# A change to a kernel

A Trainium2 kernel in raw Bass. Each change is traced through the code before it is run; then its result is given, and at the end why.

## The inputs

From the reference program:

~~~python
kernel_name = 'mk_flamingo_gated_d1_seqx_r4_95a286'
~~~

The reference program's inputs, by name, type and shape:

~~~text
x: float32 [8, 512, 256]
ctx_1024: float32 [8, 512, 256]
g_xattn: float32 [1]
g_ffn: float32 [1]
L0_xattn_Wq: float32 [256, 256]
L0_xattn_bq: float32 [256]
L0_xattn_Wk: float32 [256, 256]
L0_xattn_bk: float32 [256]
L0_xattn_Wv: float32 [256, 256]
L0_xattn_bv: float32 [256]
L0_xattn_Wo: float32 [256, 256]
L0_xattn_bo: float32 [256]
L0_ffn_clip_x: float32 [1]
L0_ffn_clip_down: float32 [1]
L0_ffn_w_gate: float32 [704, 256]
L0_ffn_w_up: float32 [704, 256]
L0_ffn_w_down: float32 [256, 704]
~~~

## The kernel

This version passes the check below. Parts that the changes do not touch are left out, as marked.

~~~python
from contextlib import ExitStack
import numpy as np
import concourse.bass as bass
from concourse import mybir
F32 = mybir.dt.float32
BF16 = mybir.dt.bfloat16
I16 = mybir.dt.int16
ALU = mybir.AluOpType
ACT = mybir.ActivationFunctionType
AX = mybir.AxisListType
B, S, D = 8, 512, 256
H, HD = 16, 16
INNER = 704
P = 128
NT = B * S // P
TPB = S // P
KC = D // P
# ... lines 18 to 26 left out
EPS = 1e-5
QMAX = 127.0
MAGIC = 12582912.0
SCALE = HD ** -0.5
NI = INNER // P
REST = INNER - NI * P
NIC = NI + 1
NROW = 2 * NIC + KC * NIC * P // D
PAIRS = NT // 8
SLOTS = 2 * NI + 1
DMA = 16
def over_batches(eng, body, count, peel_last, peel_first=1):
    for b in range(peel_first):
        body(b)
    with eng.Fori(peel_first, count - 1 if peel_last else count) as b:
        body(b)
    if peel_last:
        body(count - 1)
def wait_if(eng, sem, value):
    if not isinstance(value, int) or value > 0:
        eng.wait_ge(sem, value)
def is_first(b):
    return isinstance(b, int) and b == 0
def beyond_second(b):
    return not isinstance(b, int) or b >= 2
def is_last(b):
    return isinstance(b, int) and b == B - 1
def build(nc, a, scratch, out_dram):
    top = ExitStack()
    with top:
        def sb(stack, name, shape, dt=F32):
            return stack.enter_context(nc.sbuf_tensor(name, shape, dt))
        def ps(stack, name, shape, dt=F32):
            return stack.enter_context(nc.psum_tensor(name, shape, dt))
        def sem(name):
            return top.enter_context(nc.semaphore(name))
        X = sb(top, "X", [P, NT, D])
# ... lines 64 to 71 stand in the diff
        onesf = sb(top, "onesf", [P, P])
        gates = sb(top, "gates", [P, 4])
        tanhg = sb(top, "tanhg", [P, 2])
        clipe = sb(top, "clipe", [P, 2])
        clips = sb(top, "clips", [P, 2])
        bo_b = sb(top, "bo_b", [P, D])
        wf = sb(top, "wf", [P, NROW, D])
        wfq = sb(top, "wfq", [P, NROW, D], BF16)
        wd = wf[:, 2 * NIC:NROW, :].rearrange("p r n -> p (r n)").rearrange("p (c n) -> p c n", c=KC)
        wdq = wfq[:, 2 * NIC:NROW, :].rearrange("p r n -> p (r n)").rearrange("p (c n) -> p c n", c=KC)
        wmax = sb(top, "wmax", [P, NROW])
        wscale = sb(top, "wscale", [P, NROW])
        winv = sb(top, "winv", [P, NROW])
        WD = NROW - KC
        wgT = sb(top, "wgT", [P, KC, NIC * P], BF16)
        wuT = sb(top, "wuT", [P, KC, NIC * P], BF16)
# ... lines 88 to 106 stand in the diff
                      [(mean[:, cols], tmp[0][:], half, ALU.mult),
                       (tmp[3][:], tmp[1][:], quarter, ALU.mult),
                       (tmp[4][:], tmp[2][:], per, ALU.mult)],
# ... lines 110 to 126 stand in the diff
        wo_raw = sb(mid, "wo_raw", [P, KC, D])
        bv_col = sb(mid, "bv_col", [P, KC])
        bv_rep = sb(mid, "bv_rep", [P, KC, P])
        bo_raw = sb(mid, "bo_raw", [P, D])
        q6 = [sb(mid, f"q6_{g}", [ROWS + MROWS, HPU, S], BF16) for g in range(UPB)]
        k6 = [sb(mid, f"k6_{g}", [ROWS + MROWS, HPU, S], BF16) for g in range(UPB)]
        parts = sb(mid, "parts", [P, 4, 3, S], BF16)
        unit_in = [sem(f"unit_in{g}") for g in range(UPB)]
        NLOAD = 2 * NTERM * DMA
        def load_unit(sp, b, g, which=(0, 1)):
            both = ((k6[g], TERMS_K, 2), (q6[g], TERMS_Q, 0))
            for dst, terms, c0 in (both[w] for w in which):
                for t, n in enumerate(terms):
                    src = scratch[n, c0 + g // 2, (g % 2) * 64:(g % 2) * 64 + 64, bass.ds(b * S, S)]
                    sp.dma_start(dst[t * HD:(t + 1) * HD, :, :], src.rearrange("(h d) t -> d h t", d=HD)).then_inc(unit_in[g], DMA)
        work = sb(mid, "work", [P, 4, 2, S])
        bias = sb(mid, "bias", [P, 4])
        cs = sb(mid, "cs", [P, 2, S])
        stA = ExitStack()
# ... lines 146 to 154 stand in the diff
        v_ps = ps(psA, "v_ps", [P, TPB, D])
        k_ps = ps(psA, "k_ps", [P, 2, S])
        bias_in = sem("bias_in")
        x0_in = sem("x0_in")
# ... lines 159 to 162 left out
        gate_in = sem("gate_in")
        late_in = sem("late_in")
        const_ready = sem("const_ready")
# ... lines 166 to 172 stand in the diff
        xnT_ready = sem("xnT_ready")
        v_ready = sem("v_ready")
        v_kept = sem("v_kept")
        qk_ready = sem("qk_ready")
# ... lines 177 to 183 stand in the diff
        stored = [sem(f"stored{i}") for i in range(4)]
        NSTORE = 3 * DMA
        def rope(dve, b, i):
# ... lines 187 to 192 stand in the diff
            o = i + 1 - 2 * h
            nc.vector.scalar_tensor_tensor(work[:, i, 1, :], src[:, 1 - h, :], bias[:, o:o + 1], cs[:, 1, :], ALU.add, ALU.mult).then_inc(rot_ready, 1)
        def rope_sum(eng, ns, b, i):
# ... lines 196 to 220 stand in the diff
        CONSTS = 5
        with nc.Block() as block:
            @block.sync
            def _(sp):
                ctx_v = a["ctxT"].rearrange("(c p) t -> p c t", p=P)
                x_v = a["x"].rearrange("(t p) d -> p t d", p=P)
# ... lines 227 to 252 stand in the diff
                sp.dma_start(wv[:], a["wvT"].rearrange("(c p) n -> p c n", p=P)).then_inc(v_in, DMA)
# ... lines 254 to 263 stand in the diff
                        sp.dma_start(wf[lo:lo + REST, row + NI, :], a[name][NI * P:INNER, :]).then_inc(late_in, DMA)
                wd_v = a["w_down"].rearrange("(c p) n -> p c n", p=P)
                sp.dma_start(wd[:, :, 0:INNER], wd_v).then_inc(late_in, DMA)
                sp.dma_start(wd[:, :, INNER:NIC * P], wd_v[:, :, NI * P:INNER]).then_inc(late_in, DMA)
# ... lines 268 to 291 stand in the diff
                    pe.wait_ge(xn_ready, TPB * (b + 1))
                    for c in range(KC):
                        if not is_first(b):
                            pe.wait_ge(xnT_ready, KC * (b - 1) + c + 1)
                        for t in range(TPB):
                            last = nc.tensor.transpose(xT_ps[:, c, t * P:(t + 1) * P], xn[:, t, c * P:(c + 1) * P], ident[:])
                        last.then_inc(xT_ready, 1)
                    if is_first(b):
                        pe.wait_ge(v_in, DMA)
                    for j in range(2):
                        if not is_first(b):
# ... lines 303 to 309 stand in the diff
                    else:
                        pe.wait_ge(rot_ready, 4 * (b - 1) + 4)
                    for m in range(2):
                        for c in range(KC):
                            if m == 0:
# ... lines 315 to 321 stand in the diff
                    act.wait_ge(shift_ready, b + 1)
                    wait_if(act, xT_ready, KC * b)
# ... lines 324 to 330 stand in the diff
                            mid_part(act, b - 1, i)
                        for i in (2, 3):
                            hi_part(act, b - 1, i)
                    for c in range(KC):
                        act.wait_ge(xT_ready, KC * b + c + 1)
                        if c == 0:
                            wait_if(act, qk_ready, 2 * b)
                        nc.scalar.activation(xnT[:, c, :], xT_ps[:, c, :], ACT.Copy).then_inc(xnT_ready, 1)
                    if not is_first(b):
                        for i in (2, 3):
                            mid_part(act, b - 1, i)
                    for j in range(2):
                        act.wait_ge(v_ready, 2 * b + j + 1)
                        nc.scalar.activation(V[:, bass.ds(TPB * b + 2 * j, 2), :], v_ps[:, 2 * j:2 * j + 2, :], ACT.Copy).then_inc(v_kept, 1)
                    for i in (0, 1):
                        hi_part(act, b, i)
                    if not is_last(b):
                        normalise(b + 1)
                normalise(0)
                over_batches(act, body, B, True, 2)
                act.wait_ge(gate_in, DMA)
                nc.scalar.activation(tanhg[:], gates[:, 0:2], ACT.Tanh).then_inc(tanh_ready, 1)
                nc.scalar.activation(clipe[:], gates[:, 2:4], ACT.Exp, scale=-1.0).then_inc(tanh_ready, 1)
            @block.vector
# ... lines 355 to 362 stand in the diff
                        for i in (2, 3):
# ... lines 364 to 407 stand in the diff
                    nc.gpsimd.memset(ln_const[:, i, :], value).then_inc(ln_const_ready, 1)
                for m, value in ((ident, 0.0), (identb, 0.0), (onesf, 1.0)):
                    nc.gpsimd.memset(m[:], value).then_inc(const_ready, 1)
                pool.wait_ge(const_ready, 3)
# ... lines 412 to 424 stand in the diff
        prob = [sb(stB, f"prob{i}", [P, HPU, S]) for i in range(2)]
        v_u = [sb(stB, f"v_u{i}", [P, TPB, HPU, 32]) for i in range(2)]
        negm = [sb(stB, f"negm{i}", [P, HPU * TPB]) for i in range(2)]
        msplit = [sb(stB, f"msplit{i}", [P, 2, HPU * TPB], BF16) for i in range(2)]
        mrow = [sb(stB, f"mrow{i}", [2 * HPU * TPB, P], BF16) for i in range(2)]
        oT = sb(stB, "oT", [P, S])
        recip = sb(stB, "recip", [P, TPB, HPU])
        attn = sb(stB, "attn", [P, TPB, D])
        attnT = sb(stB, "attnT", [P, 2, 2, KC, P])
        diag = sb(stB, "diag", [P, KC, P])
# ... lines 435 to 463 left out
        w_int = sem("w_int")
        wT_ready = sem("wT_ready")
        wT_kept = sem("wT_kept")
        diag_ready = sem("diag_ready")
# ... lines 468 to 470 left out
        woT_ready = sem("woT_ready")
# ... lines 472 to 476 left out
        def wait_bank_read(eng, read, u, i):
            n = 16 * u + i
            back = {0: 4, 1: 2, 2: 4, 15: 2}.get(i, 3)
            if not isinstance(n, int) or n >= back:
                eng.wait_ge(read, n - back + 1)
# ... lines 482 to 486 left out
        with nc.Block() as block:
            @block.sync
            def _(sp):
                def max_rows(n, g):
                    sp.wait_ge(mrow_ready, n + 1)
                    for i in range(MROWS):
                        sp.dma_start(q6[g][ROWS + i:ROWS + i + 1, :, :].rearrange("o h (t p) -> o (h t) p", p=P),
                                     mrow[g % 2][i * HPU * TPB:(i + 1) * HPU * TPB, :]).then_inc(mrow_in[g], DMA)
                def body(b):
                    for g in range(UPB):
                        u = UPB * b + g
                        nb, ng = (b + 1, g - 1) if g else (b, 3)
                        if not (is_last(b) and g):
                            if not (is_first(b) and g == 0):
                                sp.wait_ge(st_ready, 16 * u)
                            load_unit(sp, nb, ng)
                        if not (is_last(b) and g == 3):
                            max_rows(u + 1, (g + 1) % UPB)
# ... lines 505 to 508 left out
                for i in range(4):
                    sp.wait_ge(stored[i], B * NSTORE)
                over_batches(sp, body, B, True)
            @block.tensor
            def _(pe):
# ... lines 514 to 551 left out
                def weight_transpose(n):
                    pe.wait_ge(w_int, 1)
# ... lines 554 to 558 left out
                def down_scales():
                    pe.wait_ge(diag_ready, KC)
# ... lines 561 to 578 left out
                def attn_transpose(b, hf):
# ... lines 580 to 588 left out
                    for t in range(2):
                        for c in range(KC):
                            at = (2 * t + c) * P
                            last = nc.tensor.transpose(dst[:, at:at + P], attn[:, 2 * hf + t, c * P:(c + 1) * P], ident[:])
                    last.then_inc(atT_ready, 1)
                def project(b, hf):
# ... lines 595 to 603 left out
                    pe.wait_ge(woT_ready, 1)
# ... lines 605 to 609 left out
                def body(b):
                    for g in range(UPB):
                        u = UPB * b + g
                        mb, mg = (b, g + 2) if g < 2 else (b + 1, g - 2)
                        ahead = not (is_last(b) and g >= 2)
# ... lines 615 to 661 left out
            def _(act):
                def exps(b, g, kt, hs):
                    s = TPB * (UPB * b + g) + kt
                    for h in hs:
# ... lines 666 to 668 left out
                        nc.scalar.activation(prob[kt % 2][:, h, :], st_ps[bank(HPU * kt + h)][:], ACT.Exp, scale=SCALE).then_inc(exp_done, 1)
                def take_max(b, g):
                    act.wait_ge(maxT_ready, UPB * b + g + 2)
                    nc.scalar.activation(mrow[(g + 1) % 2][:], misc_ps[0:2 * HPU * TPB, 0:P // 2].bitcast(BF16), ACT.Copy).then_inc(mrow_ready, 1)
                def take_out(b, g):
# ... lines 674 to 677 left out
                    nc.scalar.activation(oT[:], pv_ps[:], ACT.Copy).then_inc(oT_ready, 1)
                def take_attn(b, hf):
                    act.wait_ge(atT_ready, 2 * (b - 1) + hf + 1)
                    src = mx_ps[0] if is_tail(b) and hf else misc_ps
                    nc.scalar.activation(attnT[:, hf].rearrange("p t c q -> p (t c q)"), src[:], ACT.Copy).then_inc(attnT_ready, 1)
                def body(b):
                    for g in range(UPB):
                        for kt in range(TPB):
                            if kt == 1 and not (is_first(b) and g == 0):
                                take_out(b, g)
                            exps(b, g, kt, (0, 1))
                            if kt == 1 and not (is_last(b) and g == 3):
                                take_max(b, g)
                            if kt >= 2 and g == 1 and not is_first(b):
                                take_attn(b, kt - 2)
                            exps(b, g, kt, (2, 3))
# ... lines 694 to 706 left out
            def _(dve):
                def maxima(b, g, h, qts):
                    for qt in qts:
                        n = 16 * (UPB * b + g) + 4 * h + qt
                        dve.wait_ge(mx_ready, n + 1)
                        nc.vector.tensor_reduce(negm[g % 2][:, h * TPB + qt:h * TPB + qt + 1], mx_ps[bank(TPB * h + qt)][:], op=ALU.max,
                                                axis=AX.X, negate=True).then_inc(mx_read, 1)
# ... lines 714 to 723 left out
                def residual(b, hf):
# ... lines 725 to 728 left out
                    nc.vector.tensor_tensor(xt, src.rearrange("p (t d) -> p t d", t=2), xt, ALU.add).then_inc(x1_ready, 1)
                def x1_statistics(b, hf):
                    dve.wait_ge(x1_ready, 2 * (b - 1) + hf + 1)
                    for t in range(2):
                        T = TPB * (b - 1) + 2 * hf + t
                        nc.vector.bn_stats(stats[:, bass.ds(T, 1), :].rearrange("p o s -> p (o s)"),
                                           X[:, bass.ds(T, 1), :].rearrange("p o d -> p (o d)")).then_inc(stats_ready[1], 1)
                def x1_normalise(b):
                    dve.wait_ge(ln_ready[1], b + 1)
                    for t in range(TPB):
                        T = TPB * b + t
                        nc.vector.tensor_scalar(V[:, bass.ds(T, 1), :].rearrange("p o d -> p (o d)"), X[:, bass.ds(T, 1), :].rearrange("p o d -> p (o d)"),
                                                mean[:, bass.ds(T, 1)], rstd[:, bass.ds(T, 1)], ALU.subtract, ALU.mult).then_inc(xn_done, 1)
# ... lines 742 to 744 left out
                def body(b):
                    for g in range(UPB):
                        mb, mg = (b, g + 2) if g < 2 else (b + 1, g - 2)
                        ahead = not (is_last(b) and g >= 2)
                        for kt in range(TPB):
                            if ahead:
                                maxima(mb, mg, kt, (0, 1))
                            if kt == 0 and not (is_first(b) and g < 2):
                                normalise(b, g)
                            if kt == 2 and g >= 2 and not is_first(b):
                                residual(b, g - 2)
                            if ahead:
                                maxima(mb, mg, kt, (2, 3))
                            if kt == 3 and g >= 2 and not is_first(b):
                                x1_statistics(b, g - 2)
                            if g == 1 and kt == 2 and beyond_second(b):
                                x1_largest(b - 2)
                            if is_first(b):
                                weight_maxima(TPB * g + kt)
                            if is_last(b) and g >= 2 and 4 * (g - 2) + kt < NWT:
                                keep_weights(4 * (g - 2) + kt)
                            if is_last(b) and g == 3 and kt == 1:
                                dve.wait_ge(ds_ready, 1)
                                nc.vector.tensor_scalar(dscale[:], mx_ps[1][:, 0:D], tanhg[:, 1:2], None, ALU.mult).then_inc(ds_read, 1)
                pieces = [(wgT[:].rearrange("p c (i q) -> p (c i) q", q=P), 0, 12), (wuT[:].rearrange("p c (i q) -> p (c i) q", q=P), 12, 24),
                          (wdT[:].rearrange("p i (c q) -> p (i c) q", q=P), 24, 36)]
                def weight_maxima(n):
                    if n == 0:
                        dve.wait_ge(late_in, 11 * DMA)
                    if n < 12:
                        nc.vector.tensor_reduce(wmax[:, n:n + 1], wf[:, n, :], op=ALU.max, axis=AX.X, apply_absolute_value=True).then_inc(w_step, 1)
                    elif n < 12 + KC:
                        i = n - 12
                        nc.vector.tensor_reduce(wmax[:, WD + i:WD + i + 1], wd[:, i, 0:INNER], op=ALU.max, axis=AX.X,
                                                apply_absolute_value=True).then_inc(w_step, 1)
                    elif n == 14:
                        dve.wait_ge(w_step, 2 * NIC + KC)
                        for lo, hi in ((0, 2 * NIC), (WD, NROW)):
                            last = nc.vector.tensor_scalar(wscale[:, lo:hi], wmax[:, lo:hi], 1.0 / QMAX, None, ALU.mult)
                        last.then_inc(w_step, 1)
                        dve.wait_ge(tanh_ready, 2)
                        nc.vector.tensor_scalar(clips[:], clipe[:], 1.0, QMAX, ALU.add, ALU.mult).then_inc(clip_step, 1)
                    else:
                        dve.wait_ge(w_step, 2 * NIC + KC + 1)
                        for lo, hi in ((0, 2 * NIC), (WD, NROW)):
                            last = nc.vector.reciprocal(winv[:, lo:hi], wscale[:, lo:hi])
                        last.then_inc(w_step, 1)
                        dve.wait_ge(clip_step, 1)
                        nc.vector.reciprocal(clips[:], clips[:])
                def keep_weights(n):
                    dve.wait_ge(wT_ready, n + 1)
                    for dst, lo, hi in pieces:
                        s0, s1 = max(lo, 8 * n), min(hi, 8 * n + 8)
# ... lines 798 to 812 stand in the diff
                    maxima(0, 1, h, range(TPB))
                dve.wait_ge(bo_ready, 1)
                nc.vector.tensor_scalar(bo_b[:], bo_b[:], tanhg[:, 0:1], None, ALU.mult).then_inc(bo_ready, 1)
                body(0)
                body(1)
                with dve.Fori(2, B - 1) as b:
# ... lines 819 to 827 left out
                ln_moments(nc.vector, dve, 1, B - 1)
                x1_normalise(B - 1)
                x1_largest(B - 1)
            @block.gpsimd
            def _(pool):
# ... lines 833 to 840 stand in the diff
                pool.wait_ge(v_blank, 2)
                for i in range(2):
                    nc.gpsimd.memset(v_u[i][:, :, :, HD:HD + 1], 1.0).then_inc(v_blank, 1)
                def split_max(b, g):
                    u = UPB * b + g
                    pool.wait_ge(mx_read, 16 * u + 16)
                    if not (is_first(b) and g < 2):
                        pool.wait_ge(maxT_ready, u - 1)
                    nc.gpsimd.tensor_tensor(msplit[g % 2][:, 0, :], negm[g % 2][:], onesf[:, 0:HPU * TPB], ALU.mult).then_inc(msplit_step, 1)
                    pool.wait_ge(msplit_step, u + 1)
                    nc.gpsimd.tensor_tensor(msplit[g % 2][:, 1, :], negm[g % 2][:], msplit[g % 2][:, 0, :], ALU.subtract).then_inc(msplit_ready, 1)
                def unit_values(b, g):
                    u = UPB * b + g
                    if not (is_first(b) and g < 2):
# ... lines 855 to 866 stand in the diff
                            x1_normalise(b - 2)
                        if g == 2:
                            for t in range(TPB):
                                xt = X[:, bass.ds(TPB * b + t, 1), :].rearrange("p o d -> p (o d)")
                                last = nc.gpsimd.tensor_tensor(xt, xt, bo_b[:], ALU.add)
                            last.then_inc(xb_ready, 1)
                def x1_normalise(b):
                    pool.wait_ge(ln_ready[1], b + 1)
                    tiles = bass.ds(TPB * b, TPB)
                    m, s = (v[:, tiles].unsqueeze(2).broadcast_to([P, TPB, D]) for v in (mean, rstd))
                    nc.gpsimd.tensor_tensor(V[:, tiles, :], X[:, tiles, :], m, ALU.subtract).then_inc(xn_step, 1)
                    pool.wait_ge(xn_step, b + 1)
                    nc.gpsimd.tensor_tensor(V[:, tiles, :], V[:, tiles, :], s, ALU.mult).then_inc(xn_done, TPB)
                pool.wait_ge(v_blank, 4)
                unit_values(0, 0)
# ... lines 882 to 898 stand in the diff
                body(B - 1)
                ln_moments(nc.gpsimd, pool, 1, B - 2)
                for b in (B - 2, B - 1):
                    ln_power(pool, 1, b)
# ... lines 903 to 968 left out
        def wait_product(eng, p, s):
            if s in BY_POOL:
                eng.wait_ge(hg_ready, NPOOL * p + BY_POOL.index(s) + 1)
            else:
                eng.wait_ge(hv_ready, NDVE * p + sum(t not in BY_POOL for t in range(s + 1)))
# ... lines 974 to 986 left out
        with nc.Block() as block:
            @block.tensor
            def _(pe):
                def spread(n):
                    pe.wait_ge(amax_ready, n + 1)
                    nc.tensor.transpose(spread_ps, amax[:, n:n + 1].broadcast_to([P, P]), ident[:]).then_inc(spread_ready, 1)
# ... lines 993 to 1055 left out
            def _(act):
                def body(p):
                    for s, (ck, c) in enumerate(SLOT):
                        act.wait_ge(gu_ready, SLOTS * p + s + 1)
                        up, us = ring_user(p, s, UR)
                        if not no_slot(up):
                            wait_product(act, up, us)
                        nc.scalar.activation(sil[s % UR], g_ps[s % GR], ACT.Silu, scale=gscale[:, c:c + 1]).then_inc(sil_ready, 1)
                        if s in BY_POOL:
                            j = BY_POOL.index(s)
                            bp, bj = ring_user(p, j, UBR, NPOOL)
                            if not no_slot(bp):
                                act.wait_ge(hg_ready, NPOOL * bp + bj + 1)
                            nc.scalar.activation(upb[j % UBR], u_ps[s % UR], ACT.Copy, scale=gscale[:, NIC + c:NIC + c + 1]).then_inc(upb_ready, 1)
                        if s == 7 and not last_pair(p):
                            keep_chunk(p + 1)
                def keep_chunk(p):
                    act.wait_ge(xqT_ready, 2 * p + 1)
                    nc.scalar.activation(xqT[0], xqT_ps, ACT.Copy).then_inc(xqT_kept[0], 1)
# ... lines 1075 to 1115 left out
                def body(p):
                    for s, (ck, c) in enumerate(SLOT):
                        if s not in BY_POOL:
                            n = SLOTS * p + s
                            dve.wait_ge(sil_ready, n + 1)
                            nc.vector.scalar_tensor_tensor(hst[:, bass.ds(n, 1), :].rearrange("p o t -> p (o t)"), u_ps[s % UR],
                                                           gscale[:, NIC + c:NIC + c + 1], sil[s % UR], ALU.mult, ALU.mult).then_inc(hv_ready, 1)
                        if s in LARGEST:
                            back, j = LARGEST[s]
                            if not no_slot(p - back):
                                largest(p - back, j)
                        if s == 2:
                            keep_chunk(p)
                        if not last_pair(p):
                            if s == 3:
                                clip_x(p + 1, 0)
                            if s == 7:
                                clip_x(p + 1, 1)
# ... lines 1134 to 1231 left out
~~~

## The check

Each version is built for the chip and then run in the instruction-level simulator with its race detector on. The run must end, and the outputs must be finite and agree with the reference within bounds. A version can fail by a data race, a semaphore race, a deadlock, NaN or inf, wrong values, a read of memory that it has not written, or a refusal by the build. The simulator fills memory that was never written with NaN and refuses most reads of bytes that still belong to an earlier tile.

## Change 1, to the kernel above

~~~diff
--- before.py
+++ after.py
@@ -64,8 +64,6 @@
         V = sb(top, "V", [P, NT, D])
         stats = sb(top, "stats", [P, NT, 6])
         mean = sb(top, "mean", [P, NT])
-        negmean = sb(top, "negmean", [P, NT])
-        shift = sb(top, "shift", [P, NT])
         rstd = sb(top, "rstd", [P, NT])
         ident = sb(top, "ident", [P, P])
         identb = sb(top, "identb", [P, P], BF16)
@@ -88,19 +86,19 @@
         wdT = sb(top, "wdT", [P, NIC, D], BF16)
         xmax = sb(top, "xmax", [P, B])
         dscale = sb(top, "dscale", [P, D])
-        LN_CONST = (0.5, 0.25, 1.0 / D, EPS, -0.5)
+        LN_CONST = (0.5, 0.25, 1.0 / D, EPS, -0.5, -1.0)
         ln_const = sb(top, "ln_const", [P, len(LN_CONST), TPB])
         ln_tmp = [[sb(top, f"ln_tmp{k}_{i}", [P, TPB]) for i in range(8)] for k in range(2)]
         ln_const_ready = sem("ln_const_ready")
         stats_ready = [sem("x_stats"), sem("x1_stats")]
         ln_step = [sem("ln_step_x"), sem("ln_step_x1")]
         ln_ready = [sem("ln_ready_x"), sem("ln_ready_x1")]
-        LN_STEPS = [10, 9]
+        LN_STEPS = 9
         def ln_moments(ns, eng, k, b):
             eng.wait_ge(stats_ready[k], TPB * (b + 1))
             tmp, step = ln_tmp[k], ln_step[k]
             cols = bass.ds(TPB * b, TPB)
-            half, quarter, per, eps, neg_half = (ln_const[:, i, :] for i in range(len(LN_CONST)))
+            half, quarter, per, eps = (ln_const[:, i, :] for i in range(4))
             levels = [[(tmp[0][:], stats[:, cols, 1], stats[:, cols, 4], ALU.add),
                        (tmp[1][:], stats[:, cols, 1], stats[:, cols, 4], ALU.subtract),
                        (tmp[2][:], stats[:, cols, 2], stats[:, cols, 5], ALU.add)],
@@ -110,17 +108,15 @@
                       [(tmp[5][:], tmp[3][:], tmp[1][:], ALU.mult),
                        (tmp[6][:], tmp[4][:], eps, ALU.add)],
                       [(tmp[7][:], tmp[5][:], tmp[6][:], ALU.add)]]
-            if k == 0:
-                levels[1].append((negmean[:, cols], tmp[0][:], neg_half, ALU.mult))
             done = 0
             for level in levels:
                 if done:
-                    eng.wait_ge(step, LN_STEPS[k] * b + done)
+                    eng.wait_ge(step, LN_STEPS * b + done)
                 for out, x0, x1, op in level:
                     ns.tensor_tensor(out, x0, x1, op).then_inc(step, 1)
                 done += len(level)
         def ln_power(eng, k, b):
-            eng.wait_ge(ln_step[k], LN_STEPS[k] * (b + 1))
+            eng.wait_ge(ln_step[k], LN_STEPS * (b + 1))
             nc.gpsimd.tensor_tensor(rstd[:, bass.ds(TPB * b, TPB)], ln_tmp[k][7][:], ln_const[:, 4, :], ALU.pow).then_inc(ln_ready[k], 1)
         mid = ExitStack()
         woT = sb(mid, "woT", [P, KC, D])
@@ -146,9 +142,15 @@
         wq = sb(stA, "wq", [P, KC, D])
         wk = sb(stA, "wk", [P, KC, D])
         wv = sb(stA, "wv", [P, KC, D])
-        ctx = sb(stA, "ctx", [P, KC, S])
+        ctx = [sb(stA, f"ctx{i}", [P, KC, S]) for i in range(2)]
         xn = sb(stA, "xn", [P, TPB, D])
         xnT = sb(stA, "xnT", [P, KC, S])
+        x_stats = sb(stA, "x_stats", [P, TPB, 6])
+        moments = sb(stA, "moments", [P, TPB, 2])
+        x_spread = sb(stA, "x_spread", [P, TPB])
+        x_rstd = sb(stA, "x_rstd", [P, TPB])
+        negmean = sb(stA, "negmean", [P, TPB])
+        shift = sb(stA, "shift", [P, TPB])
         psA = ExitStack()
         xT_ps = ps(psA, "xT_ps", [P, KC, S])
         q_ps = ps(psA, "q_ps", [P, 2, S])
@@ -166,7 +168,10 @@
         tanh_ready = sem("tanh_ready")
         clip_step = sem("clip_step")
         w_step = sem("w_step")
-        ctx_in = [sem(f"ctx_in{i}") for i in range(2)]
+        ctx_in = sem("ctx_in")
+        x_stats_ready = sem("x_stats_ready")
+        moments_ready = sem("moments_ready")
+        x_spread_step = sem("x_spread_step")
         shift_ready = sem("shift_ready")
         xn_ready = sem("xn_ready")
         xT_ready = sem("xT_ready")
@@ -177,7 +182,6 @@
         rot_ready = sem("rot_ready")
         roped = sem("roped")
         roped_last = sem("roped_last")
-        hi_ready = sem("hi_ready")
         r1_ready = sem("r1_ready")
         mid_ready = sem("mid_ready")
         lo_ready = sem("lo_ready")
@@ -187,6 +191,7 @@
             h = i % 2
             dve.wait_ge(qk_ready, 2 * b + i // 2 + 1)
             if not is_first(b):
+                dve.wait_ge(mid_ready, 4 * (b - 1) + i + 1)
                 dve.wait_ge(lo_ready, 4 * (b - 1) + i + 1)
             src = (k_ps, q_ps)[i // 2]
             nc.vector.scalar_tensor_tensor(work[:, i, 0, :], src[:, h, :], bias[:, i:i + 1], cs[:, 0, :], ALU.add, ALU.mult)
@@ -196,25 +201,32 @@
             eng.wait_ge(rot_ready, 4 * b + i + 1)
             ns.tensor_tensor(work[:, i, 0, :], work[:, i, 0, :], work[:, i, 1, :], ALU.add if i % 2 else ALU.subtract)\
                 .then_inc(roped_last if i == 3 else roped, 1)
+        def top_half(w):
+            return w.bitcast(BF16).rearrange("p (s two) -> p s two", two=2)[:, :, 1]
+        def wait_roped(eng, b, i):
+            if i == 3:
+                eng.wait_ge(roped_last, b + 1)
+            else:
+                eng.wait_ge(roped, 3 * b + i + 1)
         def hi_part(act, b, i):
-            if i == 3:
-                act.wait_ge(roped_last, b + 1)
-            else:
-                act.wait_ge(roped, 3 * b + i + 1)
+            wait_roped(act, b, i)
             if not is_first(b):
                 act.wait_ge(stored[i], NSTORE * b)
-            nc.scalar.activation(parts[:, i, 0, :], work[:, i, 0, :], ACT.Copy).then_inc(hi_ready, 1)
-        def rest_part(dve, b, i):
-            dve.wait_ge(hi_ready, 4 * b + i + 1)
-            nc.vector.tensor_tensor(work[:, i, 1, :], work[:, i, 0, :], parts[:, i, 0, :], ALU.subtract).then_inc(r1_ready, 1)
+            nc.scalar.activation(parts[:, i, 0, :], top_half(work[:, i, 0, :]), ACT.Copy)
+        def rest_part(eng, ns, b, i):
+            wait_roped(eng, b, i)
+            ns.tensor_tensor(work[:, i, 1, :], work[:, i, 0, :], top_half(work[:, i, 0, :]), ALU.subtract).then_inc(r1_ready, 1)
         def mid_part(act, b, i):
             act.wait_ge(r1_ready, 4 * b + i + 1)
-            nc.scalar.activation(parts[:, i, 1, :], work[:, i, 1, :], ACT.Copy).then_inc(mid_ready, 1)
+            nc.scalar.activation(parts[:, i, 1, :], top_half(work[:, i, 1, :]), ACT.Copy).then_inc(mid_ready, 1)
         def lo_part(pool, b, i):
-            pool.wait_ge(mid_ready, 4 * b + i + 1)
-            nc.gpsimd.tensor_tensor(parts[:, i, 2, :], work[:, i, 1, :], parts[:, i, 1, :], ALU.subtract).then_inc(lo_ready, 1)
+            pool.wait_ge(r1_ready, 4 * b + i + 1)
+            if not is_first(b):
+                pool.wait_ge(stored[i], NSTORE * b)
+            nc.gpsimd.tensor_tensor(parts[:, i, 2, :], work[:, i, 1, :], top_half(work[:, i, 1, :]), ALU.subtract).then_inc(lo_ready, 1)
         scr_rows = scratch.rearrange("n (w c) f t -> n w (c f) t", w=2).rearrange("n w (h e d) t -> n w e h d t", e=2, d=HD // 2)
         def store(sp, b, i):
+            sp.wait_ge(mid_ready, 4 * b + i + 1)
             sp.wait_ge(lo_ready, 4 * b + i + 1)
             for n in range(3):
                 sp.dma_start(scr_rows[n, 1 - i // 2, i % 2, :, :, bass.ds(b * S, S)], parts[:, i, n, :]).then_inc(stored[i], DMA)
@@ -227,26 +239,26 @@
                 def load_x(b, arrived):
                     tiles = bass.ds(TPB * b, TPB)
                     sp.dma_start(X[:, tiles, :], x_v[:, tiles, :]).then_inc(arrived, DMA)
-                def load_ctx(b, hf):
-                    at = hf * 2 * P
-                    if not is_first(b):
-                        sp.wait_ge(v_ready, 2 * (b - 1) + hf + 1)
-                    sp.dma_start(ctx[:, :, at:at + 2 * P], ctx_v[:, :, bass.ds(b * S + at, 2 * P)]).then_inc(ctx_in[hf], DMA)
-                def body(b, unit=None):
+                def load_ctx(b):
+                    if b >= 2:
+                        sp.wait_ge(v_ready, 2 * (b - 1))
+                    sp.dma_start(ctx[b % 2][:], ctx_v[:, :, b * S:(b + 1) * S]).then_inc(ctx_in, DMA)
+                UNITS = {3: (0, 0), 4: (0, 1), 5: (1, 0), 6: (1, 1)}
+                def body(b):
                     for i in range(3):
                         store(sp, b - 1, i)
-                    if not is_last(b):
-                        for hf in range(2):
-                            load_ctx(b + 1, hf)
-                    store(sp, b - 1, 3)
-                    if unit is not None:
-                        load_unit(sp, 0, unit)
-                    else:
+                    if b + 2 < B:
+                        load_ctx(b + 2)
                         sp.wait_ge(x_in, DMA * (b + 1))
                         load_x(b + 2, x_in)
+                    store(sp, b - 1, 3)
+                    if b == 3:
+                        for i in range(4):
+                            sp.wait_ge(stored[i], NSTORE)
+                    if b in UNITS:
+                        load_unit(sp, 0, UNITS[b][0], (UNITS[b][1],))
                 sp.dma_start(wk[:], a["wkT"].rearrange("(c p) n -> p c n", p=P)).then_inc(k_in, DMA)
-                for hf in range(2):
-                    load_ctx(0, hf)
+                load_ctx(0)
                 load_x(0, x0_in)
                 sp.dma_start(bias[:], a["bkq"]).then_inc(bias_in, DMA)
                 sp.dma_start(cs[:], a["rope"]).then_inc(bias_in, DMA)
@@ -254,10 +266,10 @@
                 sp.dma_start(wq[:], a["wqT"].rearrange("(c p) n -> p c n", p=P)).then_inc(q_in, DMA)
                 load_x(1, x_in)
                 sp.dma_start(gates[:], a["gates"].partition_broadcast(P)).then_inc(gate_in, DMA)
-                for hf in range(2):
-                    load_ctx(1, hf)
+                load_ctx(1)
                 sp.wait_ge(x_in, DMA)
                 load_x(2, x_in)
+                load_ctx(2)
                 for row, name in ((0, "w_gate"), (NIC, "w_up")):
                     sp.dma_start(wf[:, row:row + NI, :], a[name][0:NI * P, :].rearrange("(c p) n -> p c n", p=P)).then_inc(late_in, DMA)
                     for lo in (0, REST):
@@ -268,24 +280,19 @@
                 sp.dma_start(wo_raw[:], a["woT"].rearrange("(c p) n -> p c n", p=P)).then_inc(late_in, DMA)
                 sp.dma_start(bo_raw[:], a["bo"].partition_broadcast(P)).then_inc(late_in, DMA)
                 sp.dma_start(bv_col[:], a["bv_col"]).then_inc(late_in, DMA)
-                for b in range(1, B - 2):
+                for b in range(1, B):
                     body(b)
-                for i in range(4):
-                    sp.wait_ge(stored[i], NSTORE)
-                body(B - 2, 0)
-                body(B - 1, 1)
             @block.tensor
             def _(pe):
-                def body(b):
-                    for hf in range(2):
-                        pe.wait_ge(ctx_in[hf], DMA * (b + 1))
+                def body(b, odd):
+                    pe.wait_ge(ctx_in, DMA * (b + 1))
                     if is_first(b):
                         pe.wait_ge(k_in, DMA)
                     else:
                         pe.wait_ge(rot_ready, 4 * (b - 1) + 2)
                     for m in range(2):
                         for c in range(KC):
-                            last = nc.tensor.matmul(k_ps[:, m, :], wk[:, c, m * P:(m + 1) * P], ctx[:, c, :], start=(c == 0), stop=(c == KC - 1))
+                            last = nc.tensor.matmul(k_ps[:, m, :], wk[:, c, m * P:(m + 1) * P], ctx[odd][:, c, :], start=(c == 0), stop=(c == KC - 1))
                     last.then_inc(qk_ready, 1)
                     if is_first(b):
                         pe.wait_ge(const_ready, CONSTS)
@@ -303,7 +310,7 @@
                             pe.wait_ge(v_kept, 2 * (b - 1) + j + 1)
                         for t in (2 * j, 2 * j + 1):
                             for c in range(KC):
-                                last = nc.tensor.matmul(v_ps[:, t, :], ctx[:, c, t * P:(t + 1) * P], wv[:, c, :], start=(c == 0), stop=(c == KC - 1))
+                                last = nc.tensor.matmul(v_ps[:, t, :], ctx[odd][:, c, t * P:(t + 1) * P], wv[:, c, :], start=(c == 0), stop=(c == KC - 1))
                         last.then_inc(v_ready, 1)
                     if is_first(b):
                         pe.wait_ge(q_in, DMA)
@@ -315,7 +322,11 @@
                                 pe.wait_ge(xnT_ready, KC * b + c + 1)
                             last = nc.tensor.matmul(q_ps[:, m, :], wq[:, c, m * P:(m + 1) * P], xnT[:, c, :], start=(c == 0), stop=(c == KC - 1))
                     last.then_inc(qk_ready, 1)
-                over_batches(pe, body, B, False)
+                body(0, 0)
+                body(1, 1)
+                with pe.Fori(1, B // 2) as pair:
+                    for odd in range(2):
+                        body(2 * pair + odd, odd)
             @block.scalar
             def _(act):
                 def normalise(b):
@@ -324,7 +335,7 @@
                     for t in range(TPB):
                         T = TPB * b + t
                         nc.scalar.activation(xn[:, t, :], X[:, bass.ds(T, 1), :].rearrange("p o d -> p (o d)"), ACT.Identity,
-                                             bias=shift[:, bass.ds(T, 1)], scale=rstd[:, bass.ds(T, 1)]).then_inc(xn_ready, 1)
+                                             bias=shift[:, t:t + 1], scale=x_rstd[:, t:t + 1]).then_inc(xn_ready, 1)
                 def body(b):
                     if not is_first(b):
                         for i in (0, 1):
@@ -355,8 +366,11 @@
             def _(dve):
                 def statistics(b, ts):
                     for t in ts:
-                        nc.vector.bn_stats(stats[:, bass.ds(TPB * b + t, 1), :].rearrange("p o s -> p (o s)"),
-                                           X[:, bass.ds(TPB * b + t, 1), :].rearrange("p o d -> p (o d)")).then_inc(stats_ready[0], 1)
+                        nc.vector.bn_stats(x_stats[:, t, :], X[:, bass.ds(TPB * b + t, 1), :].rearrange("p o d -> p (o d)")).then_inc(x_stats_ready, 1)
+                def x_moments():
+                    for t in range(TPB):
+                        last = nc.vector.bn_aggr(moments[:, t, :], x_stats[:, t, :])
+                    last.then_inc(moments_ready, 1)
                 def body(b):
                     ahead = not is_last(b)
                     if not is_first(b):
@@ -364,44 +378,50 @@
                             rope(dve, b - 1, i)
                     if ahead:
                         dve.wait_ge(x_in, DMA * (b + 1))
+                        dve.wait_ge(shift_ready, b + 1)
                         statistics(b + 1, (0, 1))
                     if not is_first(b):
                         rope_sum(dve, nc.vector, b - 1, 3)
                     if ahead:
                         statistics(b + 1, (2, 3))
+                        dve.wait_ge(x_stats_ready, TPB * (b + 2))
                     if not is_first(b):
                         for i in (2, 3):
-                            rest_part(dve, b - 1, i)
+                            rest_part(dve, nc.vector, b - 1, i)
+                    if ahead:
+                        x_moments()
                     for i in (0, 1):
                         rope(dve, b, i)
-                    if ahead:
-                        dve.wait_ge(ln_ready[0], b + 1)
-                        ln_moments(nc.vector, dve, 0, b + 1)
                     for i in (0, 1):
-                        rest_part(dve, b, i)
-                dve.wait_ge(ln_const_ready, len(LN_CONST))
+                        rest_part(dve, nc.vector, b, i)
                 dve.wait_ge(x0_in, DMA)
                 statistics(0, range(TPB))
-                ln_moments(nc.vector, dve, 0, 0)
+                dve.wait_ge(x_stats_ready, TPB)
+                x_moments()
                 dve.wait_ge(bias_in, 2 * DMA)
                 over_batches(dve, body, B, True, 2)
+                for i in (2, 3):
+                    rope(dve, B - 1, i)
             @block.gpsimd
             def _(pool):
                 def scale_and_shift(b):
-                    ln_power(pool, 0, b)
-                    pool.wait_ge(ln_ready[0], b + 1)
-                    cols = bass.ds(TPB * b, TPB)
-                    nc.gpsimd.tensor_tensor(shift[:, cols], negmean[:, cols], rstd[:, cols], ALU.mult).then_inc(shift_ready, 1)
+                    pool.wait_ge(moments_ready, b + 1)
+                    if not is_first(b):
+                        pool.wait_ge(xn_ready, TPB * b)
+                    nc.gpsimd.tensor_tensor(x_spread[:], moments[:, :, 1], ln_const[:, 3, :], ALU.add).then_inc(x_spread_step, 1)
+                    nc.gpsimd.tensor_tensor(negmean[:], moments[:, :, 0], ln_const[:, 5, :], ALU.mult).then_inc(x_spread_step, 1)
+                    pool.wait_ge(x_spread_step, 3 * b + 2)
+                    nc.gpsimd.tensor_tensor(x_rstd[:], x_spread[:], ln_const[:, 4, :], ALU.pow).then_inc(x_spread_step, 1)
+                    pool.wait_ge(x_spread_step, 3 * b + 3)
+                    nc.gpsimd.tensor_tensor(shift[:], negmean[:], x_rstd[:], ALU.mult).then_inc(shift_ready, 1)
                 def body(b):
                     if not is_first(b):
                         lo_part(pool, b - 1, 0)
                         rope_sum(pool, nc.gpsimd, b - 1, 2)
-                        lo_part(pool, b - 1, 1)
-                        lo_part(pool, b - 1, 2)
-                    rope_sum(pool, nc.gpsimd, b, 0)
-                    if not is_first(b):
-                        lo_part(pool, b - 1, 3)
-                    rope_sum(pool, nc.gpsimd, b, 1)
+                        for i in (1, 2, 3):
+                            lo_part(pool, b - 1, i)
+                    for i in (0, 1):
+                        rope_sum(pool, nc.gpsimd, b, i)
                     if not is_last(b):
                         scale_and_shift(b + 1)
                 for i, value in enumerate(LN_CONST):
@@ -412,13 +432,14 @@
                 for m in (ident, identb):
                     nc.gpsimd.affine_select(out=m[:], in_=m[:], compare_op=ALU.not_equal, fill=1.0, base=0,
                                             pattern=[[-1, P]], channel_multiplier=1).then_inc(const_ready, 1)
+                pool.wait_ge(ln_const_ready, len(LN_CONST))
                 scale_and_shift(0)
                 pool.wait_ge(shift_ready, 1)
                 for g in range(UPB):
                     last = nc.gpsimd.memset(k6[g][ROWS:ROWS + MROWS, :, :], 1.0)
                 last.then_inc(const_ready, 1)
                 pool.wait_ge(const_ready, CONSTS + 1)
-                over_batches(pool, body, B, True)
+                over_batches(pool, body, B, True, 2)
         psA.close()
         stA.close()
         stB = ExitStack()
@@ -798,15 +819,8 @@
                         if s0 < s1:
                             last = nc.vector.tensor_copy(dst[:, s0 - lo:s1 - lo, :], mx_bf[n % 2][:, s0 - 8 * n:s1 - 8 * n, :])
                     last.then_inc(wT_kept, 1)
-                for i in (2, 3):
-                    rope(dve, B - 1, i)
                 for h in range(HPU):
                     maxima(0, 0, h, range(TPB))
-                    if h == 0:
-                        rope_sum(dve, nc.vector, B - 1, 3)
-                    if h == 1:
-                        for i in (2, 3):
-                            rest_part(dve, B - 1, i)
                 dve.wait_ge(wobv_ready, 1)
                 nc.vector.tensor_tensor(bo_b[:], misc_ps[:, 0:D], bo_raw[:], ALU.add).then_inc(bo_ready, 1)
                 for h in range(HPU):
@@ -833,8 +847,11 @@
                 for c in range(KC):
                     nc.gpsimd.tensor_tensor(bv_rep[:, c, :], onesf[:], bv_col[:, c:c + 1].broadcast_to([P, P]), ALU.mult).then_inc(bv_ready, 1)
                 lo_part(pool, B - 1, 0)
-                rope_sum(pool, nc.gpsimd, B - 1, 2)
-                for i in (1, 2, 3):
+                for i in (2, 3):
+                    rope_sum(pool, nc.gpsimd, B - 1, i)
+                lo_part(pool, B - 1, 1)
+                for i in (2, 3):
+                    rest_part(pool, nc.gpsimd, B - 1, i)
                     lo_part(pool, B - 1, i)
                 for i in range(2):
                     nc.gpsimd.memset(v_u[i][:, :, :, HD:32], 0.0).then_inc(v_blank, 1)
@@ -855,12 +872,30 @@
                         pool.wait_ge(pv_done, TPB * (u - 1))
                     src = V[:, bass.ds(TPB * b, TPB), g * HPU * HD:(g + 1) * HPU * HD].rearrange("p t (h d) -> p t h d", d=HD)
                     nc.gpsimd.tensor_copy(v_u[g % 2][:, :, :, 0:HD], src).then_inc(v_unit, 1)
+                def prepare_weights(g):
+                    if g == 0:
+                        nc.gpsimd.tensor_tensor(woT[:], wo_raw[:], tanhg[:, 0:1].unsqueeze(2).broadcast_to([P, KC, D]), ALU.mult).then_inc(woT_ready, 1)
+                        pool.wait_ge(w_step, 2 * NIC + KC + 2)
+                    if g < 2:
+                        for i in range(NIC * g, NIC * (g + 1)):
+                            nc.gpsimd.tensor_scalar(wf[:, i, :], wf[:, i, :], winv[:, i:i + 1], MAGIC, ALU.mult, ALU.add)
+                    if g == 2:
+                        for c in range(KC):
+                            nc.gpsimd.tensor_tensor(diag[:, c, :], ident[:], wscale[:, WD + c:WD + c + 1].broadcast_to([P, P]), ALU.mult).then_inc(diag_ready, 1)
+                        for c in range(KC):
+                            last = nc.gpsimd.tensor_scalar(wd[:, c, :], wd[:, c, :], winv[:, WD + c:WD + c + 1], MAGIC, ALU.mult, ALU.add)
+                        last.then_inc(w_step, 1)
+                    if g == 3:
+                        pool.wait_ge(w_step, 2 * NIC + KC + 3)
+                        nc.gpsimd.tensor_scalar(wfq[:], wf[:], -MAGIC, 1.0, ALU.add, ALU.mult).then_inc(w_int, 1)
                 def body(b):
                     for g in range(UPB):
                         if not (is_last(b) and g == 3):
                             nb, ng = (b, g + 1) if g < 3 else (b + 1, 0)
                             split_max(nb, ng)
                             unit_values(nb, ng)
+                        if isinstance(b, int) and b == 1:
+                            prepare_weights(g)
                         if g == 0 and beyond_second(b):
                             ln_moments(nc.gpsimd, pool, 1, b - 2)
                             ln_power(pool, 1, b - 2)
@@ -882,17 +917,6 @@
                 split_max(0, 0)
                 pool.wait_ge(bo_ready, 2)
                 body(0)
-                pool.wait_ge(w_step, 2 * NIC + KC + 2)
-                for i in range(2 * NIC):
-                    nc.gpsimd.tensor_scalar(wf[:, i, :], wf[:, i, :], winv[:, i:i + 1], MAGIC, ALU.mult, ALU.add)
-                nc.gpsimd.tensor_tensor(woT[:], wo_raw[:], tanhg[:, 0:1].unsqueeze(2).broadcast_to([P, KC, D]), ALU.mult).then_inc(woT_ready, 1)
-                for c in range(KC):
-                    nc.gpsimd.tensor_tensor(diag[:, c, :], ident[:], wscale[:, WD + c:WD + c + 1].broadcast_to([P, P]), ALU.mult).then_inc(diag_ready, 1)
-                for c in range(KC):
-                    last = nc.gpsimd.tensor_scalar(wd[:, c, :], wd[:, c, :], winv[:, WD + c:WD + c + 1], MAGIC, ALU.mult, ALU.add)
-                last.then_inc(w_step, 1)
-                pool.wait_ge(w_step, 2 * NIC + KC + 3)
-                nc.gpsimd.tensor_scalar(wfq[:], wf[:], -MAGIC, 1.0, ALU.add, ALU.mult).then_inc(w_int, 1)
                 body(1)
                 with pool.Fori(2, B - 1) as b:
                     body(b)
~~~

### Trace

1. The diff, hunk by hunk.
- Hunk 1: drops `negmean` and `shift` from `top`.
- Hunks 2-3: add a sixth constant, set `LN_STEPS` to 9, drop the k == 0 branch.
- Hunk 4: `ctx` becomes two buffers, with new small statistics tiles in `stA`.
- Hunks 5-6: `ctx_in` becomes one semaphore, three semaphores are added, `hi_ready` goes.
- Hunks 7-8: `rope` waits on `mid_ready`; the bf16 split truncates through `top_half`; `store` waits on both parts.
- Hunks 9-11: SP's `load_ctx`, `load_x` and `load_unit` schedule.
- Hunks 12-14: PE takes `odd` and loops over pairs.
- Hunks 15-18: ScalarE, DVE and pool use `bn_aggr` and `x_rstd`.
- Hunks 19-22: the last batch's ropes move, weight preparation moves into pool's `body(1)`.

2. Is `LN_STEPS = 9` right? The remaining levels hold 3 + 3 + 2 + 1 = 9 increments. For b = 0 the waits are 3, 6, 8, and `ln_power` waits 9; for b = 7 it waits 72. The count agrees.

3. Space: `ctx` adds 2 x 512 x 4 = 4096 bytes and the statistics tiles under 200 bytes, all in `stA`. `stA` is then about 6 (three weights) + 8 + 4 + 4 = 22 KiB. It is closed before `stB`, which starts from the same base and whose printed tiles alone take 16 (`prob`) + 4 (`v_u`) + 2 + 4 + 4 + 1 = 31 KiB. `top` shrinks, so the larger stage does not grow.

4. New statistics. `bn_aggr` writes mean and variance; pool computes `x_spread` = variance + EPS with index 3, `negmean` with index 5, `x_rstd` with index 4, the power -0.5. All six constants are awaited by `pool.wait_ge(ln_const_ready, len(LN_CONST))`. For b = 0 the steps wait 2 then 3; for b = 7, 23 then 24. Is a tile overwritten early? `x_rstd` and `shift` for b are written after `pool.wait_ge(xn_ready, TPB * b)`, so batch b - 1 was normalised. `x_stats` and `moments` are rewritten after DVE's `wait_ge(shift_ready, b + 1)`. Both reuses are ordered. DVE also waits `x_stats_ready` at 4(b + 2) before `x_moments`.

5. The split. `top_half` reads the upper 16 bits of fp32, an SBUF bf16 operand with step 2, aligned to 2 bytes, legal on ScalarE, DVE and pool. The truncated high part is subtracted from the same work tile, so the three terms still sum closely to the value. Does `rope` overwrite work too soon? The high copy has no increment, but it precedes `mid_part` on ScalarE's FIFO, and `rope` waits `mid_ready` and `lo_ready` at 4(b - 1) + i + 1. `lo_ready` follows `r1_ready`, so `rest_part` is over too. `lo_part` waits `stored[i]` at 48b before reuse of `parts`.

6. The last batch. `rope(dve, B - 1, 2 and 3)` now ends block 1, with `qk_ready` 16 and `mid_ready`, `lo_ready` up to 28 from body(7). Pool then does sums 2 and 3, rests 2 and 3, and lows in order. Each wait has an increment already issued or ahead of it on pool; the ScalarE tail is left out.

7. Weight preparation. In `body(1)` at g = 0 pool waits `w_step` at 12 + 2 + 2 = 16, which DVE reaches in `body(0)` at n = 15. At g = 3 it waits 17, incremented at g = 2. `split_max` and `unit_values` for the next unit come before each piece, and `woT_ready` comes at g = 0, so no cycle appears in the printed waits. PE's places for `weight_transpose` are left out.

8. Context buffer reuse: `load_ctx(m)` for m >= 2 waits `v_ready` 2(m - 1), so batch m - 2, the last reader of `ctx[m % 2]`, is finished. For m = 2 that is 2, for m = 7 it is 12. The write-after-read is closed. SP body(b) asks for `v_ready` 2(b + 1) before `store(b - 1, 3)`; PE's V product of batch b does not depend on that store, so no deadlock.

9. Who can meet PE's `pe.wait_ge(ctx_in, DMA * (b + 1))`? Each `load_ctx` does `.then_inc(ctx_in, DMA)` on one shared semaphore. SP issues `load_ctx(0)`, then x0, bias, cs, wv, wq, `load_x(1)`, gates, then `load_ctx(1)`. The lines from the load of `wk` to `load_ctx(1)` contain no wait, and `b >= 2` is false for 1. So two loads are in flight on `ctx_in`. PE's first wait is for 16. The DMA page of the Trainium skill says that a transfer's engines post their own +1 independently, and that when two DMAs in flight share one semaphore the lower threshold can be filled partly by the later one. Fifteen increments of load 0 and one of load 1 make 16 while one engine's share of `ctx[0]` is still missing.

10. Does anything else order load 0 before PE? `k_in` is a different DMA's semaphore, and that page states that completion is not FIFO per issuing engine. The first reader of `ctx[0]` is the K matmul, right after those two waits. Nothing closes it.

11. Does it recur? `load_ctx(2)` waits only for `v_ready` 2, which says nothing of load 1, so PE's wait for 32 can be met by loads 1 and 2. In the loop, `load_ctx(3)` waits `v_ready` 4, which follows PE's wait for 32, while load 2 may still be open. The neighbour `x_in` is handled otherwise: `sp.wait_ge(x_in, DMA)` stands before `load_x(2, x_in)`, so only one load is open on it. The removed code loaded the next half only after `v_ready` for the previous one, so each half's semaphore had one load open.

12. Remaining places. `unit_in` still totals all of a unit's loads; body(3) waits all four `stored` at 48 before reading `scratch`. PE's pair loop gives b = 2 to 7 with `odd` fixed, matching `ctx[b % 2]`. A semaphore and a tensor are both called `x_stats`; whether names share a space is not shown.

13. Weighing: values, space and the other handshakes hold in the printed lines. The fault met first is the wait on `ctx_in` for 16, which increments of different loads can meet. The unordered read of `ctx[0]` is its consequence. The forecast is a semaphore race at PE's first wait, with a data race on `ctx` as the less likely report.

Verdict before the run: it fails with a semaphore race (chance of passing: 10 in 100).

### Result

The version failed with a semaphore race.

~~~text
SemaphoreRace: PE (I-268) waits for semaphore $123 ctx_in >= 16, which can be met by SP (I-53) (incremented it to 16) and also by SP (I-61) (incremented it to 32): on hardware the wait may pass after either.
~~~

## Trying a fix

Step 9 found this: PE (I-268) waits for `ctx_in` >= 16, and SP's I-53 (to 16) and I-61 (to 32) share that semaphore. Step 11's later waits share the fault. Each buffer needs its own semaphore, reused only after the `v_ready` wait, which keeps both loads early.

~~~diff
--- before.py
+++ after.py
@@ -169,5 +169,5 @@
         clip_step = sem("clip_step")
         w_step = sem("w_step")
-        ctx_in = sem("ctx_in")
+        ctx_in = [sem(f"ctx_in{i}") for i in range(2)]
         x_stats_ready = sem("x_stats_ready")
         moments_ready = sem("moments_ready")
@@ -243,5 +243,5 @@
                     if b >= 2:
                         sp.wait_ge(v_ready, 2 * (b - 1))
-                    sp.dma_start(ctx[b % 2][:], ctx_v[:, :, b * S:(b + 1) * S]).then_inc(ctx_in, DMA)
+                    sp.dma_start(ctx[b % 2][:], ctx_v[:, :, b * S:(b + 1) * S]).then_inc(ctx_in[b % 2], DMA)
                 UNITS = {3: (0, 0), 4: (0, 1), 5: (1, 0), 6: (1, 1)}
                 def body(b):
@@ -285,6 +285,6 @@
             @block.tensor
             def _(pe):
-                def body(b, odd):
-                    pe.wait_ge(ctx_in, DMA * (b + 1))
+                def body(b, odd, pair):
+                    pe.wait_ge(ctx_in[odd], DMA * (pair + 1))
                     if is_first(b):
                         pe.wait_ge(k_in, DMA)
@@ -323,9 +323,9 @@
                             last = nc.tensor.matmul(q_ps[:, m, :], wq[:, c, m * P:(m + 1) * P], xnT[:, c, :], start=(c == 0), stop=(c == KC - 1))
                     last.then_inc(qk_ready, 1)
-                body(0, 0)
-                body(1, 1)
+                body(0, 0, 0)
+                body(1, 1, 0)
                 with pe.Fori(1, B // 2) as pair:
                     for odd in range(2):
-                        body(2 * pair + odd, odd)
+                        body(2 * pair + odd, odd, pair)
             @block.scalar
             def _(act):
~~~

Batch b is load b // 2 + 1 on `ctx_in[b % 2]`, so PE waits for 16, 32, 48 and 64 on each. From batch 2 on, SP's `v_ready` wait puts the next load on a semaphore after PE's wait for its previous one. One more semaphore is taken, with no new tile. A second fault may still be hidden in the new split or the moved tail, where left-out ScalarE lines matter; the printed counts agree, so passing is likely. Chance of passing: 80 in 100.

The patched version passed the check.

The run confirms the cause: with a semaphore per buffer the race is gone and nothing else is reported. It does not test the split or the moved tail alone, and the patched version was not run on a chip. The patch cures the fault and adds no order beyond PE's wait for its own load: both early loads and the two `ctx` buffers stay, at the cost of one semaphore. No other printed place needs mending; `x_in` already has one load open.

## Why change 1 failed

The deciding rule is on the DMA page of the Trainium skill: each transfer's engines post their own +1, so on a semaphore that two open loads share, a count of 16 does not show that the first has landed. Before the change each half had its own `ctx_in[hf]`, and SP waited for `v_ready`, which followed PE's wait for that half, before it loaded the next.

A chip could be harmed: the K matmul could read stale `ctx[0]`. That page reports such stale reads measured on trn2; for this kernel, not run.

The trace in hindsight. Step 9 decided it, and steps 10 and 11 rightly found no other order and a repeat at 32.

Step 1 is false in its hunk numbers. "Hunks 12-14: PE takes `odd`" should be 11 to 13, since the fourteenth is ScalarE's `normalise`. "Hunks 15-18" should be 14 to 17, and "Hunks 19-22" should be 18 to 21; the diff has 21 hunks. No later step uses them.

Recounts of 9 steps, 22 and 31 KiB, and waits 16 and 17 hold. Steps 6 and 7 leaned in part on left-out lines. The pass of the patched version settles the shared name `x_stats` and the space for this check. Step 13's less likely data race on `ctx` goes with the same repair.

To carry over. When a change double-buffers a DMA destination, check each later load that shares the semaphore. Its increments are safe if the load is ordered after the consumer's wait for the earlier load, or after the earlier load has landed in full, as the issuer's own wait on `x_in` ensures. If neither holds, one repair is to give each buffer its own semaphore and confirm that its reuse waits for the earlier load's reader.
